# Issuing halo copies from the ScalarE queue, separating look-ahead depth from resident chunks, and computing the next image's scales earlier

A Trainium2 kernel in raw Bass, reviewed for correctness before it was run.

## The reference

~~~python
import numpy as np
import jax
import jax.numpy as jnp
def _softmax(x, axis=-1):
    return jax.nn.softmax(x, axis=axis)
def _gelu(x):
    return jax.nn.gelu(x, approximate=True)
def _silu(x):
    return jax.nn.silu(x)
def _sigmoid(x):
    return jax.nn.sigmoid(x)
def _layernorm(x, axis=-1, eps=1e-5):
    m = jnp.mean(x, axis=axis, keepdims=True)
    v = jnp.var(x, axis=axis, keepdims=True)
    return (x - m) / jnp.sqrt(v + eps)
def _scatter_add(tgt, idx, src, axis=0):
    return tgt.at[idx].add(src)
def _segment_sum(src, seg, n):
    return jax.ops.segment_sum(src, seg, n)
kernel_name = 'mk_conv_preact_d2_conv_nchw32_ba6612'
def setup_inputs(seed: int = 0):
    np.random.seed(seed)
    _w = jnp.asarray
    def _rec_inputs():
        import jax
        import jax.numpy as jnp
        _gk = jax.random.key(seed)
        x = -0.0001546 + 1 * jax.random.normal(jax.random.fold_in(_gk, 1), (8, 32, 512, 512), jnp.float32)
        return x
    x = _rec_inputs()
    def _L0_conv_setup():
        import jax, jax.numpy as jnp
        import numpy as np
        from jax import lax
        S_X = 0.05
        S_W = 0.01
        S_OUT = 0.1
        QMIN, QMAX = (-128.0, 127.0)
        N, C_IN, H, W = (16, 32, 512, 512)
        C_OUT, KH, KW = (32, 3, 3)
        def _quantize(v, scale):
            return jnp.clip(jnp.round(v / scale), QMIN, QMAX)
        key = jax.random.key(seed)
        kx, kw, kb = jax.random.split(key, 3)
        x = jax.random.normal(kx, (N, C_IN, H, W), dtype=jnp.float32)
        weight = jax.random.normal(kw, (C_OUT, C_IN, KH, KW), dtype=jnp.float32) * 0.02
        bias = jax.random.normal(kb, (C_OUT,), dtype=jnp.float32) * 0.1
        return {'x': x, 'weight': weight, 'bias': bias}
    _L0_conv_all = _L0_conv_setup()
    _L0_conv_in = {k: v for k, v in _L0_conv_all.items() if k in ('weight', 'bias', )}
    del _L0_conv_all
    def _L1_conv_setup():
        import jax, jax.numpy as jnp
        import numpy as np
        K = 5
        def _adaptive_pool_matrix(size: int, k: int) -> jnp.ndarray:
            P = np.zeros((k, size), np.float32)
            for i in range(k):
                s = i * size // k
                e = -(-(i + 1) * size // k)
                P[i, s:e] = 1.0 / (e - s)
            return jnp.asarray(P)
        key = jax.random.key(seed)
        k1, k2, k3 = jax.random.split(key, 3)
        B, Cin, Cout, H, W = (8, 32, 32, 256, 256)
        x = jax.random.normal(k1, (B, Cin, H, W), jnp.float32)
        conv_w = jax.random.normal(k2, (Cout, Cin), jnp.float32) * (1.0 / np.sqrt(Cin))
        conv_b = jax.random.normal(k3, (Cout,), jnp.float32) * 0.01
        return {'x': x, 'conv_w': conv_w, 'conv_b': conv_b}
    _L1_conv_all = _L1_conv_setup()
    _L1_conv_in = {k: v for k, v in _L1_conv_all.items() if k in ('conv_w', 'conv_b', )}
    del _L1_conv_all
    return {
        "x": x,
        "L0_conv_weight": _L0_conv_in["weight"],
        "L0_conv_bias": _L0_conv_in["bias"],
        "L1_conv_conv_w": _L1_conv_in["conv_w"],
        "L1_conv_conv_b": _L1_conv_in["conv_b"],
    }
def reference(x, L0_conv_weight, L0_conv_bias, L1_conv_conv_w, L1_conv_conv_b):
    import jax
    import jax.numpy as jnp
    def _L0_conv_ref(x, weight, bias):
        import jax, jax.numpy as jnp
        import numpy as np
        from jax import lax
        S_X = 0.05
        S_W = 0.01
        S_OUT = 0.1
        QMIN, QMAX = (-128.0, 127.0)
        N, C_IN, H, W = (16, 32, 512, 512)
        C_OUT, KH, KW = (32, 3, 3)
        def _quantize(v, scale):
            return jnp.clip(jnp.round(v / scale), QMIN, QMAX)
        x_q = _quantize(x, S_X)
        w_q = _quantize(weight, S_W)
        acc = lax.conv_general_dilated(x_q, w_q, window_strides=(1, 1), padding=((1, 1), (1, 1)), rhs_dilation=(1, 1), dimension_numbers=('NCHW', 'OIHW', 'NCHW'))
        out_fp = acc * (S_X * S_W) + bias[None, :, None, None]
        out_q = jnp.clip(jnp.round(out_fp / S_OUT), QMIN, QMAX)
        return out_q * S_OUT
    def _L1_conv_ref(x, conv_w, conv_b):
        import jax, jax.numpy as jnp
        import numpy as np
        K = 5
        def _adaptive_pool_matrix(size: int, k: int) -> jnp.ndarray:
            P = np.zeros((k, size), np.float32)
            for i in range(k):
                s = i * size // k
                e = -(-(i + 1) * size // k)
                P[i, s:e] = 1.0 / (e - s)
            return jnp.asarray(P)
        B, Cin, H, W = x.shape
        feat = jnp.einsum('bihw,oi->bohw', x, conv_w) + conv_b[None, :, None, None]
        C = feat.shape[1]
        Ph = _adaptive_pool_matrix(H, K)
        Pw = _adaptive_pool_matrix(W, K)
        filt = jnp.einsum('kh,bchw,lw->bckl', Ph, feat, Pw)
        pad = (K - 1) // 2
        if (K - 1) % 2 == 0:
            p = ((pad, pad), (pad, pad))
        else:
            p = ((pad + 1, pad), (pad + 1, pad))
        inp = feat.reshape(1, B * C, H, W)
        w = filt.reshape(B * C, 1, K, K)
        out = jax.lax.conv_general_dilated(inp, w, window_strides=(1, 1), padding=p, dimension_numbers=('NCHW', 'OIHW', 'NCHW'), feature_group_count=B * C)
        return out.reshape(B, C, H, W)
    def _gn(v, G=16, eps=1e-5):
        B_, C_, H_, W_ = v.shape
        g = v.reshape(B_, G, C_ // G, H_, W_)
        m = jnp.mean(g, axis=(2, 3, 4), keepdims=True)
        s = jnp.var(g, axis=(2, 3, 4), keepdims=True)
        return ((g - m) / jnp.sqrt(s + eps)).reshape(v.shape)
    def _ln_c(v, eps=1e-6):
        m = jnp.mean(v, axis=1, keepdims=True)
        s = jnp.var(v, axis=1, keepdims=True)
        return (v - m) / jnp.sqrt(s + eps)
    def _ln_t(v, eps=1e-5):
        m = jnp.mean(v, axis=-1, keepdims=True)
        s = jnp.var(v, axis=-1, keepdims=True)
        return (v - m) / jnp.sqrt(s + eps)
    def _to_tokens(v):
        B_, C_, H_, W_ = v.shape
        return v.reshape(B_, C_, H_ * W_).transpose(0, 2, 1)
    def _from_tokens(t, like):
        B_, C_, H_, W_ = like.shape
        return t.transpose(0, 2, 1).reshape(B_, C_, H_, W_)
    x = x + _L0_conv_ref(_gn(x), L0_conv_weight, L0_conv_bias)
    x = x + _L1_conv_ref(_gn(x), L1_conv_conv_w, L1_conv_conv_b)
    return x
_drawn_inputs = setup_inputs
def setup_inputs(seed=0):
    import zlib
    import numpy as np
    out = dict(_drawn_inputs(seed))
    spreads = {}
    factors = {}
    for name, (base, spread) in spreads.items():
        noise = np.random.default_rng([zlib.crc32(name.encode()), seed]).standard_normal(out[name].shape)
        drawn = base * np.exp(spread * noise) if base else spread * noise
        out[name] = jnp.asarray(drawn.astype(out[name].dtype))
    for name, factor in factors.items():
        out[name] = (out[name] * factor).astype(out[name].dtype)
    return out
~~~

## The kernel before

This version passed the check below.

Parts that the change does not touch are left out, as marked.

~~~python
from contextlib import ExitStack
import concourse.bass as bass
from concourse import mybir
ALU = mybir.AluOpType
ACT = mybir.ActivationFunctionType
AX = mybir.AxisListType
F32 = mybir.dt.float32
F16 = mybir.dt.float16
BF16 = mybir.dt.bfloat16
I8 = mybir.dt.int8
P = 128
C = 32
H = W = 512
Q = P // C
GROUP = 2
NBINS = 5
S_X, S_W, S_OUT = 0.05, 0.01, 0.1
EPS = 1e-5
JB = 8
B_CHUNKS = H // 4 // JB
X_SLOTS = 8
RESIDENT = 6
XQ_SLOTS = 3
WP = W + 2
ROWS_IN, ROWS_OUT = 64, 60
BLOCKS = -(-H // ROWS_OUT)
HW2 = W // 2
FP = HW2 + 2
STEPS = 8
XR_SLOTS = 3
FS = 64.0
def edges(i):
    return i * H // NBINS, -(-(i + 1) * H // NBINS)
SHARED = [edges(i + 1)[0] for i in range(NBINS - 1)]
MAINS = [(0 if i == 0 else SHARED[i - 1] + 1, H if i == NBINS - 1 else SHARED[i]) for i in range(NBINS)]
EDGE_J = [s // 4 for s in SHARED]
J_SEGS = []
for _i in range(NBINS):
    J_SEGS.append((0 if _i == 0 else EDGE_J[_i - 1] + 1, H // 4 if _i == NBINS - 1 else EDGE_J[_i]))
    if _i < NBINS - 1:
        J_SEGS.append((EDGE_J[_i], EDGE_J[_i] + 1))
NSEG = len(J_SEGS)
def stat_groups():
    out = []
    for c in range(B_CHUNKS):
        j = c * JB
        while j < (c + 1) * JB:
            seg = next(n for n, (a, b) in enumerate(J_SEGS) if a <= j < b)
            left = min(J_SEGS[seg][1], (c + 1) * JB) - j
            n = left if left <= 4 else (left + 1) // 2
            out.append((c, j, j + n, seg))
            j += n
    return out
GROUPS = stat_groups()
NG = len(GROUPS)
SEG_GROUPS = [[g for g, t in enumerate(GROUPS) if t[3] == n] for n in range(NSEG)]
NTUP = NBINS * NG + 1
class Consts:
    pass
def weights_and_masks(nc, ctx, k, w0, b0, w1, b1):
    def tmp(name, shape, dt):
        return ctx.enter_context(nc.sbuf_tensor(name, shape, dt))
    w0f = tmp("w0f", [P, C, 9], F32)
    w0q = tmp("w0q", [P, C, 9], I8)
    loaded = ctx.enter_context(nc.semaphore("weights_loaded"))
    zeroed = ctx.enter_context(nc.semaphore("tables_zeroed"))
    quantised = ctx.enter_context(nc.semaphore("weights_quantised"))
    pool_chain = ctx.enter_context(nc.semaphore("mask_chain"))
    chain = ctx.enter_context(nc.semaphore("weights_chain"))
    n_loads = 0
    with nc.Block() as block:
        @block.sync
        def _(sp):
            for r in range(Q):
                rows = slice(C * r, C * r + C)
                sp.dma_start(w0f[rows, :, :], w0.rearrange("o c h w -> c o (h w)")).then_inc(loaded, 16)
                sp.dma_start(k.w1t[rows, :], w1.rearrange("o c -> c o"), allow_slow_non_contiguous=True).then_inc(loaded, 16)
                sp.dma_start(k.b0col[rows, :], b0.rearrange("(o a) -> o a", a=1)).then_inc(loaded, 16)
                sp.dma_start(k.b1col[rows, :], b1.rearrange("(o a) -> o a", a=1)).then_inc(loaded, 16)
            sp.dma_start(k.b1row[0:1, :], b1.rearrange("(a o) -> a o", a=1)).then_inc(loaded, 16)
        @block.gpsimd
        def _(pool):
# ... lines 83 to 85 left out
            for q in range(Q):
                for e in range(GROUP):
                    pool.wait_ge(pool_chain, n)
                    m = k.same_group[:, :].rearrange("p (q g e) -> p q g e", q=Q, e=GROUP)
                    pool.affine_select(out=m, in_=m, compare_op=ALU.not_equal, fill=1.0 / (Q * GROUP),
                                       base=-(C * q + e), pattern=[[0, Q], [-GROUP, C // GROUP], [0, GROUP]],
                                       channel_multiplier=1).then_inc(pool_chain, 1)
                    n += 1
                pool.wait_ge(pool_chain, n)
                m = k.same_channel[:, :].rearrange("p (q c) -> p q c", q=Q)
                pool.affine_select(out=m, in_=m, compare_op=ALU.not_equal, fill=1.0, base=-C * q,
                                   pattern=[[0, Q], [-1, C]], channel_multiplier=1).then_inc(pool_chain, 1)
                n += 1
# ... lines 99 to 104 left out
        def _(dve):
# ... lines 106 to 114 left out
            for i in range(NBINS - 1):
                for r in range(Q):
                    row = 4 * EDGE_J[i] + r
                    rows = slice(C * r, C * r + C)
                    dve.memset(k.below[rows, i:i + 1], float(row < edges(i)[1]))
                    dve.memset(k.above[rows, i:i + 1], float(row >= edges(i + 1)[0]))
            for a in range(NBINS):
                for b in range(NBINS):
                    na, nb = edges(a)[1] - edges(a)[0], edges(b)[1] - edges(b)[0]
                    dve.memset(k.bin_weight[:, a, b:b + 1], 1.0 / (na * nb))
            for m, (lo, hi) in enumerate(((0, ROWS_IN), (2, ROWS_IN), (0, H + 2 - ROWS_OUT * (BLOCKS - 1)))):
                dve.memset(k.inside[:, m, :, :], 0.0)
            link(dve.memset(k.zrow[:, :], 0.0))
            for m, (lo, hi) in enumerate(((0, ROWS_IN), (2, ROWS_IN), (0, H + 2 - ROWS_OUT * (BLOCKS - 1)))):
                dve.memset(k.inside[0:2, m, :, ROWS_IN - hi:ROWS_IN - lo], 1.0)
            dve.wait_ge(quantised, 2)
            v = w0q[:, :, :].rearrange("p o (h w) -> p w h o", h=3)
            for rr in range(Q):
                rows = slice(C * rr, C * rr + C)
                for r in range(Q):
                    if abs(rr - r) <= 1:
                        dve.tensor_copy(k.w0main[rows, :, r, :], v[rows, :, rr - r + 1, :])
                if rr % 2 == 0:
                    dve.tensor_copy(k.w0edge[rows, :, 0, :], v[rows, :, 0, :])
                else:
                    dve.tensor_copy(k.w0edge[rows, :, Q - 1, :], v[rows, :, 2, :])
                dve.tensor_copy(k.wf[rows, rr, :], k.w1t[rows, :])
# ... lines 142 to 144 left out
class Counted:
    def __init__(self, nc, ctx):
        self.nc, self.ctx, self.made = nc, ctx, []
    def __call__(self, name):
        s = self.ctx.enter_context(self.nc.semaphore(name))
        self.made.append(s)
        return s
    def start(self, eng):
        for s in self.made:
# ... lines 154 to 156 left out
class GroupStatistics:
    LINKS = 9
    def __init__(self, nc, ctx, k, sem, name, width, ps):
        def tmp(n):
            return ctx.enter_context(nc.sbuf_tensor(f"{name}_{n}", [P, width], F32))
# ... lines 162 to 169 left out
    def vector_means(self, dve, t, own):
        dve.tensor_copy(self.own_mean[:, :], own[:, :, 0]).then_inc(self.given, 1)
    def vector_spread(self, dve, t, own):
        wait(dve, self.product_done, t * 2 + 1)
        self.link(dve, t, 1, dve.tensor_copy(self.mean[:, :], self.ps[:, 0, 0:self.width]))
        self.link(dve, t, 2, dve.tensor_tensor(self.spread[:, :], self.own_mean[:, :], self.mean[:, :], ALU.subtract))
        self.link(dve, t, 3, dve.tensor_tensor(self.spread[:, :], self.spread[:, :], self.spread[:, :], ALU.mult))
        dve.tensor_tensor(self.spread[:, :], self.spread[:, :], own[:, :, 1], ALU.add).then_inc(self.given, 1)
    def vector_variance(self, dve, t):
        wait(dve, self.product_done, t * 2 + 2)
        dve.tensor_scalar(self.spread[:, :], self.ps[:, 1, 0:self.width], EPS, None, ALU.add).then_inc(self.var_ready, 1)
# ... lines 181 to 186 left out
        self.link(dve, t, 8, dve.reciprocal(self.rstd[:, :], self.half[:, :]))
    def tensor(self, pe, t):
        for i, rhs in enumerate((self.own_mean, self.spread)):
            wait(pe, self.given, t * 2 + i + 1)
            pe.matmul(self.ps[:, i, 0:self.width], self.k.same_group[:, :], rhs[:, :], start=True, stop=True).then_inc(self.product_done, 1)
    def scalar(self, act, t):
        wait(act, self.var_ready, t + 1)
        act.activation(self.root[:, :], self.spread[:, :], ACT.Sqrt).then_inc(self.root_done, 1)
def quantised_conv(nc, nb, k, x, x1, own, sums):
    with ExitStack() as ctx:
        def sb(name, shape, dt):
            return ctx.enter_context(nc.sbuf_tensor(name, shape, dt))
        sem = Counted(nc, ctx)
        N = B_CHUNKS
        xt = sb("b_x", [P, X_SLOTS, JB, W], F32)
        xs = sb("b_stream", [P, 2, JB // 2, W], F32)
        x8 = sb("b_x8", [P, JB, W], I8)
        xq = sb("b_xq", [P, XQ_SLOTS, JB, WP], BF16)
        halo = sb("b_halo", [P, JB, WP], BF16)
        q8 = sb("b_q8", [P, 2, 4, W], I8)
        st_x = sb("b_stats_x", [P, N * JB, 6], F32)
        st = sb("b_stats", [P, NTUP, 6], F32)
        cols = sb("b_cols", [P, NBINS - 1, H // 4], F32)
        cm = sb("b_cm", [P, NBINS, NG, 2], F32)
        mv = sb("b_mv", [P, 2], F32)
        mv_x = sb("b_mv_x", [P, 1, 2], F32)
        gate = sb("b_gate", [P, 1], F32)
        seg = sb("b_seg", [P, NSEG, NBINS + NBINS - 1], F32)
        scale = sb("b_scale", [P, 1], F32)
        shift = sb("b_shift", [P, 1], F32)
        ps = ctx.enter_context(nc.psum_tensor("b_ps", [P, 3, 2, 512], F32))
        ps_g = ctx.enter_context(nc.psum_tensor("b_ps_g", [P, 2, 512], F32))
        x_loaded = [sem(f"b_x_loaded{s}") for s in range(X_SLOTS)]
        x1_stored = [ctx.enter_context(nc.semaphore(f"b_x1_stored{s}")) for s in range(X_SLOTS)]
        starter = sb("b_starter", [P, X_SLOTS], F32)
        stream_loaded = [sem(f"b_stream_loaded{s}") for s in range(2)]
        stream_read = [sem(f"b_stream_read{s}") for s in range(2)]
        halo_loaded = [sem(f"b_halo_loaded{s}") for s in range(2)]
        first_read = sem("b_first_read")
        rounded = sem("b_rounded")
        cast = sem("b_cast")
        conv_done = sem("b_conv_done")
        out_rounded = sem("b_out_rounded")
        added = sem("b_added")
        scales = sem("b_scales")
        padded = sem("b_padded")
        measured = sem("b_measured")
        chain = sem("b_chain")
        all_taken = sem("b_all_taken")
        aggregated = sem("b_aggregated")
        gs = GroupStatistics(nc, ctx, k, sem, "b_gs", 1, ps_g)
        LOAD = Q * 16
        G = 4
        STREAMED = N - RESIDENT
        def wait_stored(eng, s, n):
            eng.wait_ge(x1_stored[s], n + 16)
        xv = x.rearrange("b c (n j r) w -> b n r c j w", j=JB, r=4)
        x1v = x1.rearrange("b c (n j r) w -> b n r c j w", j=JB, r=4)
        def loads_at(b, n):
            return (b + 1) * (2 * LOAD) + (0 if n < RESIDENT else LOAD if n < RESIDENT + X_SLOTS else 2 * LOAD)
        def load_chunk(sp, b, n):
            s = n % X_SLOTS
            for r in range(Q):
                sp.dma_start(xt[C * r:C * r + C, s, :, :], xv[b, n, r, :, :, :]).then_inc(x_loaded[s], 16)
        TAKEN = [[RESIDENT + n] if n < STREAMED else [] for n in range(N)]
        for j in range(RESIDENT):
            TAKEN[min(N - 1, N - X_SLOTS + 3 + j)].append(j)
        block = ctx.enter_context(nc.Block())
        @block.sync
        def _(sp):
            sem.start(sp)
            wait(sp, padded, 1)
            for i, n in enumerate([*range(RESIDENT, N), *range(RESIDENT)]):
                if i >= X_SLOTS:
                    wait(sp, first_read, i - X_SLOTS + 1)
                load_chunk(sp, 0, n)
            def load_halo(b, n):
                base = 64 * (n % 2)
                top, low = slice(base, base + C), slice(base + C, base + 2 * C)
                s = n % XQ_SLOTS
                if n < N - 1:
                    wait(sp, cast, b * N + n + 2)
                else:
                    wait(sp, conv_done, b * (G * N) + G * (n - 1))
                done = halo_loaded[n % 2]
                above = k.zrow[P - C:P, :] if n == 0 else xq[P - C:P, (n - 1) % XQ_SLOTS, JB - 1, :]
                under = k.zrow[0:C, :] if n == N - 1 else xq[0:C, (n + 1) % XQ_SLOTS, 0, :]
                sp.dma_start(halo[top, 0, :], above).then_inc(done, 16)
                sp.dma_start(halo[top, 1:JB, :], xq[P - C:P, s, 0:JB - 1, :]).then_inc(done, 16)
                sp.dma_start(halo[low, 0:JB - 1, :], xq[0:C, s, 1:JB, :]).then_inc(done, 16)
                sp.dma_start(halo[low, JB - 1, :], under).then_inc(done, 16)
            def body(b, more):
                for n in range(N + 1):
                    m = n + X_SLOTS - 3
                    if RESIDENT <= m < N:
                        wait_stored(sp, m % X_SLOTS, b * (2 * LOAD) + (LOAD if m >= X_SLOTS else 0))
                        load_chunk(sp, b, m)
                    elif more and N <= m < N + RESIDENT:
                        wait_stored(sp, m % X_SLOTS, b * (2 * LOAD) + 2 * LOAD)
                        load_chunk(sp, b + 1, m - N)
                    if more and n < STREAMED:
                        for h in range(2):
                            wait(sp, stream_read[h], b * STREAMED + n)
                            for r in range(Q):
                                sp.dma_start(xs[C * r:C * r + C, h, :, :],
                                             xv[b + 1, RESIDENT + n, r, :, JB // 2 * h:JB // 2 * (h + 1), :]).then_inc(stream_loaded[h], 16)
                    if n < N:
                        load_halo(b, n)
            with sp.Fori(0, nb - 1) as b:
                body(b, True)
            body(nb - 1, False)
        @block.scalar
        def _(act):
            wait(act, padded, 1)
            def round_x(b, n):
                if n == 0:
                    wait(act, scales, b + 1)
                wait(act, x_loaded[n % X_SLOTS], loads_at(b, n))
                wait(act, cast, b * N + n)
                act.activation(x8[:, :, :], xt[:, n % X_SLOTS, :, :], ACT.Identity, bias=shift[:, :],
                               scale=scale[:, :]).then_inc(rounded, 1)
            def widen_x(b, n):
                wait(act, rounded, b * N + n + 1)
                wait(act, conv_done, b * (G * N) + G * max(0, n - 2))
                if n >= XQ_SLOTS:
                    wait(act, halo_loaded[n % 2], b * (N // 2 * 64) + (n - 2) // 2 * 64 + 64)
                act.activation(xq[:, n % XQ_SLOTS, :, 1:W + 1], x8[:, :, :], ACT.Identity).then_inc(cast, 1)
            def round_out(b, n, i):
                g = G * n + i
                wait(act, conv_done, b * (G * N) + g + 1)
                if i % 2 == 0:
                    wait(act, added, b * (2 * N) + max(0, g // 2 - 1))
                act.activation(q8[:, i // 2, 2 * (i % 2):2 * (i % 2) + 2, :], ps[:, g % 3, :, :], ACT.Identity,
                               bias=k.q_bias[:, :], scale=S_X * S_W / S_OUT).then_inc(out_rounded, 1)
            def body(b, more):
                for n in range(N + 2):
                    if n < N:
                        round_x(b, n)
                    if n >= 2:
                        round_out(b, n - 2, 0)
                        round_out(b, n - 2, 1)
                    if n < N:
                        widen_x(b, n)
                    if n >= 2:
                        round_out(b, n - 2, 2)
                        round_out(b, n - 2, 3)
                if more:
                    gs.scalar(act, b + 1)
            gs.scalar(act, 0)
            with act.Fori(0, nb - 1) as b:
                body(b, True)
            body(nb - 1, False)
        @block.tensor
        def _(pe):
            def body(b, more):
                for n in range(N):
                    base = 64 * (n % 2)
                    for i in range(G):
                        g = G * n + i
                        wait(pe, out_rounded, b * (G * N) + max(0, g - 2))
                        if i == 0:
                            wait(pe, cast, b * N + n + 1)
                        for j in range(2):
                            for d in range(3):
                                pe.matmul(ps[:, g % 3, j, :], k.w0main[:, d, :, :].rearrange("p r o -> p (r o)"),
                                          xq[:, n % XQ_SLOTS, 2 * i + j, d:d + W], start=(d == 0), stop=False)
                        if i == 0:
                            wait(pe, halo_loaded[n % 2], b * (N // 2 * 64) + (n // 2 + 1) * 64)
                        for j in range(2):
                            for d in range(3):
                                last = pe.matmul(ps[:, g % 3, j, :], k.w0edge[base:base + 64, d, :, :].rearrange("p r o -> p (r o)"),
                                                 halo[base:base + 64, 2 * i + j, d:d + W], start=False, stop=(d == 2))
                        last.then_inc(conv_done, 1)
                if more:
                    gs.tensor(pe, b + 1)
            gs.tensor(pe, 0)
            with pe.Fori(0, nb - 1) as b:
                body(b, True)
            body(nb - 1, False)
        @block.vector
        def _(dve):
            for s in range(XQ_SLOTS):
                dve.memset(xq[:, s, :, 0:1], 0.0)
                last = dve.memset(xq[:, s, :, W + 1:W + 2], 0.0)
            last.then_inc(padded, 1)
            TAIL = 2 + 2 * NSEG + 1
            def take(tile, n, j0, rows):
                for j in range(rows):
                    last = dve.bn_stats(st_x[:, n * JB + j0 + j, :], tile[:, j, :])
                return last
            def means(t):
                dve.bn_aggr(mv_x[:, 0, :], st_x[:, :, :]).then_inc(aggregated, 1)
                wait(dve, aggregated, t + 1)
                gs.vector_means(dve, t, mv_x)
            def new_scales(t):
                gs.vector_rstd(dve, t)
                gs.link(dve, t, 9, dve.tensor_scalar(scale[:, :], gs.rstd[:, :], 1.0 / S_X, None, ALU.mult))
                dve.scalar_tensor_tensor(shift[:, :], gs.mean[:, :], -1.0, scale[:, :], ALU.mult, ALU.mult).then_inc(scales, 1)
            def body(b, more):
                tail = [0]
                def link(ins):
                    tail[0] += 1
                    ins.then_inc(chain, 1)
                    wait(dve, chain, b * TAIL + tail[0])
                for n in range(N):
                    s = n % X_SLOTS
                    for m in TAKEN[n] if more else ():
                        if m < RESIDENT:
                            wait(dve, x_loaded[m], loads_at(b + 1, m))
                            last = take(xt[:, m, :, :], m, 0, JB)
                        else:
                            for h in range(2):
                                wait(dve, stream_loaded[h], b * (STREAMED * LOAD) + (m - RESIDENT + 1) * LOAD)
                                take(xs[:, h, :, :], m, JB // 2 * h, JB // 2).then_inc(stream_read[h], 1)
                    if more and n == N - 1:
                        last.then_inc(all_taken, 1)
                        wait(dve, all_taken, b + 1)
                        dve.memset(gate[:, :], 0.0)
                        means(b + 1)
                    for h in range(2):
                        g = 2 * n + h
                        wait(dve, out_rounded, b * (G * N) + 2 * g + 2)
                        rows = xt[:, s, 4 * h:4 * h + 4, :]
                        dve.scalar_tensor_tensor(rows, q8[:, h, :, :], S_OUT, rows, ALU.mult, ALU.add).then_inc(added, 1)
                    if more and n == N - 1:
                        gs.vector_spread(dve, b + 1, mv_x)
                    wait(dve, added, b * (2 * N) + 2 * n + 2)
                    for g, (cn, j0, j1, _) in enumerate(GROUPS):
                        if cn != n:
                            continue
                        a, z = j0 - n * JB, j1 - n * JB
                        for i, (lo, hi) in enumerate(MAINS):
                            dve.bn_stats(st[:, i * NG + g, :], xt[:, s, a:z, lo:hi])
                    for i in range(0, NBINS - 1, 2):
                        lo, step = SHARED[i], SHARED[i + 1] - SHARED[i]
                        last = dve.tensor_copy(cols[:, i:i + 2, n * JB:(n + 1) * JB],
                                               xt[:, s, :, lo:lo + step + 1:step].rearrange("p j i -> p i j"))
                    last.then_inc(measured, 1)
                if more:
                    gs.vector_variance(dve, b + 1)
                wait(dve, measured, b * N + N)
                link(dve.bn_stats(st[:, NTUP - 1, :], cols[:, :, :].rearrange("p i j -> p (i j)")))
                if more:
                    new_scales(b + 1)
                dve.memset(gate[:, :], 0.0)
                link(dve.bn_aggr(mv[:, :], st[:, :, :]))
                dve.tensor_copy(own[:, bass.ds(b, 1), :], mv[:, :].rearrange("p (a t) -> p a t", a=1))
                v = st[:, 0:NBINS * NG, :].rearrange("p n (t f) -> p n t f", f=3)
                link(dve.tensor_tensor(cm[:, :, :, :].rearrange("p i g t -> p (i g) t"), v[:, :, :, 0], v[:, :, :, 1], ALU.mult))
                for m, (j0, j1) in enumerate(J_SEGS):
                    g0, g1 = SEG_GROUPS[m][0], SEG_GROUPS[m][-1] + 1
                    link(dve.tensor_reduce(seg[:, m, 0:NBINS], cm[:, :, g0:g1, :], axis=AX.XY, op=ALU.add))
                    link(dve.tensor_reduce(seg[:, m, NBINS:], cols[:, :, j0:j1], axis=AX.X, op=ALU.add))
                dve.tensor_copy(sums[:, bass.ds(b, 1), :, :], seg[:, :, :].rearrange("p m (a i) -> p a m i", a=1))
                assert tail[0] == TAIL
            for i, n in enumerate([*range(RESIDENT, N), *range(RESIDENT)]):
                wait(dve, x_loaded[n % X_SLOTS], LOAD * (i // X_SLOTS + 1))
                last = take(xt[:, n % X_SLOTS, :, :], n, 0, JB).then_inc(first_read, 1)
            wait(dve, first_read, N)
            means(0)
            gs.vector_spread(dve, 0, mv_x)
            gs.vector_variance(dve, 0)
            new_scales(0)
            with dve.Fori(0, nb - 1) as b:
                body(b, True)
            body(nb - 1, False)
        @block.gpsimd
        def _(pool):
            def body(b):
                for n in range(N):
                    s = n % X_SLOTS
                    wait(pool, measured, b * N + n + 1)
                    for r in range(Q):
                        pool.dma_start(x1v[b, n, r, :, :, :], xt[C * r:C * r + C, s, :, :]).then_inc(x1_stored[s], 16)
            for s in range(X_SLOTS):
                pool.dma_start(starter[0:1, s:s + 1], x[0, 0, 0:1, 0:1]).then_inc(x1_stored[s], 16)
            with pool.Fori(0, nb) as b:
                body(b)
            for s in range(X_SLOTS):
                wait_stored(pool, s, nb * 2 * LOAD)
def statistics_of_x1(nc, nb, k, own, mean, rstd):
    with ExitStack() as ctx:
        sem = Counted(nc, ctx)
        ps = ctx.enter_context(nc.psum_tensor("s_ps", [P, 2, 512], F32))
        gs = GroupStatistics(nc, ctx, k, sem, "s_gs", nb, ps)
        kept = sem("s_kept")
        block = ctx.enter_context(nc.Block())
        @block.sync
        def _(sp):
            sem.start(sp)
        @block.tensor
        def _(pe):
            gs.tensor(pe, 0)
        @block.scalar
        def _(act):
            gs.scalar(act, 0)
        @block.vector
        def _(dve):
            gs.vector_means(dve, 0, own)
            gs.vector_spread(dve, 0, own)
            gs.vector_variance(dve, 0)
            gs.vector_rstd(dve, 0)
            dve.tensor_copy(rstd[:, :], gs.rstd[:, :])
            dve.tensor_copy(mean[:, :], gs.mean[:, :]).then_inc(kept, 1)
            wait(dve, kept, 1)
def filters(nc, nb, k, sums, mean, rstd, table_d, bias_d):
    lots = -(-nb // 4)
    with ExitStack() as ctx:
        def sb(name, shape, dt=F32):
            return ctx.enter_context(nc.sbuf_tensor(name, shape, dt))
        def sem(name):
            return ctx.enter_context(nc.semaphore(name))
        rows = sb("f_rows", [P, nb, NBINS, 2 * NBINS - 1])
        bins = sb("f_bins", [P, nb, NBINS, NBINS])
        pooled = sb("f_pooled", [P, nb, NBINS * NBINS])
# ... lines 502 to 507 left out
        ps = ctx.enter_context(nc.psum_tensor("f_ps", [P, 3, 512], F32))
# ... lines 509 to 524 left out
        def _(dve):
# ... lines 526 to 531 left out
            for i in range(NBINS):
# ... lines 533 to 536 left out
                if i > 0:
                    link(dve.scalar_tensor_tensor(rows[:, :, i, :], sums[:, :, 2 * i - 1, :], k.above[:, i - 1:i],
                                                  rows[:, :, i, :], ALU.mult, ALU.add))
            link(dve.tensor_copy(bins[:, :, :, :], rows[:, :, :, 0:NBINS]))
# ... lines 541 to 550 left out
            for lot in range(lots):
                n = min(4, nb - 4 * lot) * C
                link(dve.tensor_scalar(fl[0:n, lot, :], ps[0:n, 1, 32 * lot:32 * lot + 25], FS, k.b1col[0:n, :], ALU.mult, ALU.add))
                link(dve.tensor_copy(split[0:n, lot, 0, :], fl[0:n, lot, :]))
# ... lines 555 to 575 left out
        def _(sp):
            sp.wait_ge(tables_ready, 1)
            for lot in range(lots):
                n = min(4, nb - 4 * lot)
                for a in range(2):
                    sp.dma_start(table_d[4 * lot:4 * lot + n, a, :, :, :].rearrange("b o t m -> b o (t m)"),
# ... lines 582 to 585 left out
def depthwise(nc, nb, k, x1, rstd, table_d, bias_d, out):
    with ExitStack() as ctx:
        def sb(name, shape, dt):
            return ctx.enter_context(nc.sbuf_tensor(name, shape, dt))
        def sem(name):
            return ctx.enter_context(nc.semaphore(name))
# ... lines 592 to 598 left out
        cps = ctx.enter_context(nc.psum_tensor("c_cps", [P, 2, 8, P], F32))
        tps = ctx.enter_context(nc.psum_tensor("c_tps", [P, 2, 4, HW2], F32))
# ... lines 601 to 605 left out
        zh_done, zl_done = sem("c_zh_done"), sem("c_zl_done")
        conv_done, fh_done, fl_done = sem("c_conv_done"), sem("c_fh_done"), sem("c_fl_done")
        band_done, summed = sem("c_band_done"), sem("c_summed")
        N = BLOCKS
        TILES = N * STEPS
        assert TILES % XR_SLOTS == 0
        last_rows = H - ROWS_OUT * (N - 1)
        def valid(i):
            return (2 if i == 0 else 0), min(ROWS_IN, H + 2 - ROWS_OUT * i)
        def rows_out(i):
            return min(ROWS_OUT, H - ROWS_OUT * i)
        x1v = x1.rearrange("b c h (q w) -> b q c h w", q=Q)
        block = ctx.enter_context(nc.Block())
        @block.sync
        def _(sp):
# ... lines 621 to 634 left out
            with sp.Fori(0, nb) as b:
                load_x1(b, 0)
                sp.wait_ge(conv_done, b * TILES)
                sp.dma_start(bias[0:2, :], bias_d[b, :, :]).then_inc(bias_loaded, 16)
                sp.wait_ge(band_done, b * TILES)
# ... lines 640 to 645 left out
                for i in range(N + 1):
                    for s in range(STEPS):
                        if i >= 1:
                            load_xr(b, i - 1, s)
                        if i + 1 < N and s == 2:
                            load_x1(b, i + 1)
        @block.gpsimd
# ... lines 653 to 668 left out
        def taken(part):
            return slice(64 * (part // 2) + part % 2, 64 * (part // 2) + 64, 2)
        def ready(eng, b, i):
            eng.wait_ge(x1_loaded, b * (N * Q * 16) + (i + 1) * (Q * 16))
            if i in (0, N - 1):
                eng.wait_ge(zero_rows, b * 2 + (1 if i == 0 else 2))
        def convert_order(i, s):
            out = []
            if 1 <= i < N and s < 2:
                out.append((i, 2 + s))
            if i + 1 < N and s >= STEPS - 2:
                out.append((i + 1, s - (STEPS - 2)))
            return out
        @block.scalar
        def _(act):
            def high(b, i, part):
                ready(act, b, i)
                if i == 0:
                    act.wait_ge(conv_done, b * TILES)
                else:
                    act.wait_ge(conv_done, b * TILES + STEPS * (i - 1) + 4 * (part // 2 + 1))
                act.activation(z[:, 0, part // 2, part % 2, :, :], xt[:, ::-1, taken(part)], ACT.Identity,
                               scale=rs[:, :]).then_inc(zh_done, 1)
            act.wait_ge(cleared, 1)
            with act.Fori(0, nb) as b:
# ... lines 694 to 696 left out
                for i in range(N):
                    act.wait_ge(band_done, b * TILES + max(0, STEPS * (i - 1)))
                    for s in range(STEPS):
                        for blk, part in convert_order(i, s):
                            high(b, blk, part)
                        act.wait_ge(conv_done, b * TILES + STEPS * i + s + 1)
                        dst = feat[:, i % 2, 0, :, 1:FP - 1].rearrange("p o (q j) -> p o q j", q=Q)[:, :, :, 8 * s:8 * s + 8]
                        act.activation(dst, cps[:, s % 2, :, :].rearrange("p j (q o) -> p o q j", q=Q), ACT.Identity).then_inc(fh_done, 1)
        @block.vector
        def _(dve):
            def low(b, i, part):
                dve.wait_ge(zh_done, b * (4 * N) + 4 * i + part + 1)
                dve.scalar_tensor_tensor(z[:, 1, part // 2, part % 2, :, :], xt[:, ::-1, taken(part)], rs[:, :],
                                         z[:, 0, part // 2, part % 2, :, :], ALU.mult, ALU.subtract).then_inc(zl_done, 1)
            dve.wait_ge(cleared, 1)
            with dve.Fori(0, nb) as b:
# ... lines 713 to 718 left out
                for part in range(4):
                    low(b, 0, part)
                for i in range(N + 1):
                    for s in range(STEPS):
                        if i == N - 2 and s == 3:
                            dve.wait_ge(zl_done, b * (4 * N) + 4 * (N - 1))
                            dve.memset(xt[:, valid(N - 1)[1]:, :], 0.0).then_inc(zero_rows, 1)
                        for blk, part in convert_order(i, s):
                            if blk == N - 1 and part == 0:
                                dve.wait_ge(zero_rows, b * 2 + 2)
                            low(b, blk, part)
                        if i < N:
                            dve.wait_ge(fh_done, b * TILES + STEPS * i + s + 1)
# ... lines 732 to 746 left out
        def _(pe):
            wh = k.wh[:, :, :].rearrange("p q o -> p (q o)")
            wl = k.wl[:, :, :].rearrange("p q o -> p (q o)")
            def pointwise(b, i, s):
                if s % 4 == 0:
                    pe.wait_ge(zl_done, b * (4 * N) + 4 * i + 2 * (s // 4 + 1))
                if i == 0 and s == 0:
                    pe.wait_ge(bias_loaded, b * 16 + 16)
                pe.wait_ge(fl_done, b * TILES + max(0, STEPS * i + s - 1))
                m = 1 if i == 0 else 2 if i == N - 1 else 0
                inside = k.inside[:, m, :, :].rearrange("p a h -> p (a h)")
                flat = cps[:, s % 2, :, :].rearrange("p j n -> p (j n)")
                for h in range(2):
                    pe.matmul(flat[:, 512 * h:512 * h + 512], inside, bias[:, :], start=True, stop=False)
                    for j in range(4 * h, 4 * h + 4):
# ... lines 762 to 765 left out
                        last = pe.matmul(dst, zl, wh, start=False, stop=(j % 4 == 3))
                last.then_inc(conv_done, 1)
            def banded(b, i, s):
                if s == 0:
                    pe.wait_ge(fl_done, b * TILES + STEPS * (i + 1))
                if i == 0 and s % 2 == 0:
                    pe.wait_ge(t_loaded[s // 2], b * 32 + 32)
                pe.wait_ge(summed, b * TILES + max(0, STEPS * i + s - 1))
# ... lines 774 to 788 left out
def conv_preact_2(nc, x, w0, b0, w1, b1, out):
    nb = x.shape[0]
    x1 = nc.dram_tensor("x1_scratch", [nb, C, H, W], F32).ap()
    table_d = nc.dram_tensor("table_scratch", [nb, 2, C, 2, P * 6], F16).ap()
    bias_d = nc.dram_tensor("bias_scratch", [nb, 2, 512], F16).ap()
    with ExitStack() as ctx:
        def sb(name, shape, dt):
            return ctx.enter_context(nc.sbuf_tensor(name, shape, dt))
# ... lines 797 to 809 left out
        k.below = sb("below", [P, NBINS - 1], F32)
        k.above = sb("above", [P, NBINS - 1], F32)
        k.bin_weight = sb("bin_weight", [P, NBINS, NBINS], F32)
        k.inside = sb("inside", [P, 3, 2, ROWS_IN], F16)
        k.zrow = sb("zrow", [P, WP], BF16)
        own = sb("own", [P, nb, 2], F32)
        mean = sb("mean", [P, nb], F32)
# ... lines 817 to 819 left out
        with nc.sbuf_tensor("sums", [P, nb, NSEG, 2 * NBINS - 1], F32) as sums:
# ... lines 821 to 824 left out
_INS = ["x", "L0_conv_weight", "L0_conv_bias", "L1_conv_conv_w", "L1_conv_conv_b"]
_OUTS = [((8, 32, 512, 512), "float32")]
def kernel(**inputs):
# ... lines 828 to 833 left out
    for name in _INS:
        a = _np.ascontiguousarray(inputs[name])
        arrays[f"in_{name}_dram"] = a
        args.append(nc.dram_tensor(f"in_{name}_dram", a.shape, _mybir.dt.from_np(a.dtype), kind="ExternalInput").ap())
    for i, (shape, dtype) in enumerate(_OUTS):
        dt = _mybir.dt.from_np(_np.dtype(dtype))
        args.append(nc.dram_tensor(f"out_{i}_dram", shape, dt, kind="ExternalOutput").ap())
    conv_preact_2(nc, *args)
    r = _run(nc, [arrays], core_ids=[0])
    got = tuple(r.results[0][f"out_{i}_dram"] for i in range(len(_OUTS)))
    return got[0]
~~~

## The change

The quantised convolution keeps slots of x in SBUF, streams the remaining chunks of the next image for its group statistics, and copies halo rows between partitions for the row-crossing taps. The change moves the halo copies from the sync queue to the ScalarE queue, right after the casts that produce their data, so that x prefetch no longer waits behind them. It also separates the number of chunks loaded ahead (`AHEAD = 6`) from the number whose statistics are read in place (`RESIDENT = 4`). With that split the next image's statistics finish one chunk earlier, and its scales are ready before the tail reductions.

~~~diff
--- before.py
+++ after.py
@@ -18,9 +18,10 @@
 EPS = 1e-5
 JB = 8
 B_CHUNKS = H // 4 // JB
 X_SLOTS = 8
-RESIDENT = 6
+AHEAD = 6
+RESIDENT = 4
 XQ_SLOTS = 3
 WP = W + 2
 ROWS_IN, ROWS_OUT = 64, 60
 BLOCKS = -(-H // ROWS_OUT)
@@ -242,57 +243,40 @@
             eng.wait_ge(x1_stored[s], n + 16)
         xv = x.rearrange("b c (n j r) w -> b n r c j w", j=JB, r=4)
         x1v = x1.rearrange("b c (n j r) w -> b n r c j w", j=JB, r=4)
         def loads_at(b, n):
-            return (b + 1) * (2 * LOAD) + (0 if n < RESIDENT else LOAD if n < RESIDENT + X_SLOTS else 2 * LOAD)
+            return (b + 1) * (2 * LOAD) + (0 if n < AHEAD else LOAD if n < AHEAD + X_SLOTS else 2 * LOAD)
         def load_chunk(sp, b, n):
             s = n % X_SLOTS
             for r in range(Q):
                 sp.dma_start(xt[C * r:C * r + C, s, :, :], xv[b, n, r, :, :, :]).then_inc(x_loaded[s], 16)
         TAKEN = [[RESIDENT + n] if n < STREAMED else [] for n in range(N)]
         for j in range(RESIDENT):
-            TAKEN[min(N - 1, N - X_SLOTS + 3 + j)].append(j)
+            TAKEN[N - X_SLOTS + 3 + j].append(j)
         block = ctx.enter_context(nc.Block())
         @block.sync
         def _(sp):
             sem.start(sp)
             wait(sp, padded, 1)
-            for i, n in enumerate([*range(RESIDENT, N), *range(RESIDENT)]):
+            for i, n in enumerate([*range(AHEAD, N), *range(AHEAD)]):
                 if i >= X_SLOTS:
                     wait(sp, first_read, i - X_SLOTS + 1)
                 load_chunk(sp, 0, n)
-            def load_halo(b, n):
-                base = 64 * (n % 2)
-                top, low = slice(base, base + C), slice(base + C, base + 2 * C)
-                s = n % XQ_SLOTS
-                if n < N - 1:
-                    wait(sp, cast, b * N + n + 2)
-                else:
-                    wait(sp, conv_done, b * (G * N) + G * (n - 1))
-                done = halo_loaded[n % 2]
-                above = k.zrow[P - C:P, :] if n == 0 else xq[P - C:P, (n - 1) % XQ_SLOTS, JB - 1, :]
-                under = k.zrow[0:C, :] if n == N - 1 else xq[0:C, (n + 1) % XQ_SLOTS, 0, :]
-                sp.dma_start(halo[top, 0, :], above).then_inc(done, 16)
-                sp.dma_start(halo[top, 1:JB, :], xq[P - C:P, s, 0:JB - 1, :]).then_inc(done, 16)
-                sp.dma_start(halo[low, 0:JB - 1, :], xq[0:C, s, 1:JB, :]).then_inc(done, 16)
-                sp.dma_start(halo[low, JB - 1, :], under).then_inc(done, 16)
             def body(b, more):
                 for n in range(N + 1):
                     m = n + X_SLOTS - 3
-                    if RESIDENT <= m < N:
+                    if AHEAD <= m < N:
                         wait_stored(sp, m % X_SLOTS, b * (2 * LOAD) + (LOAD if m >= X_SLOTS else 0))
                         load_chunk(sp, b, m)
-                    elif more and N <= m < N + RESIDENT:
+                    elif more and N <= m < N + AHEAD:
                         wait_stored(sp, m % X_SLOTS, b * (2 * LOAD) + 2 * LOAD)
                         load_chunk(sp, b + 1, m - N)
                     if more and n < STREAMED:
                         for h in range(2):
                             wait(sp, stream_read[h], b * STREAMED + n)
                             for r in range(Q):
                                 sp.dma_start(xs[C * r:C * r + C, h, :, :],
                                              xv[b + 1, RESIDENT + n, r, :, JB // 2 * h:JB // 2 * (h + 1), :]).then_inc(stream_loaded[h], 16)
-                    if n < N:
-                        load_halo(b, n)
             with sp.Fori(0, nb - 1) as b:
                 body(b, True)
             body(nb - 1, False)
         @block.scalar
@@ -310,8 +294,23 @@
                 wait(act, conv_done, b * (G * N) + G * max(0, n - 2))
                 if n >= XQ_SLOTS:
                     wait(act, halo_loaded[n % 2], b * (N // 2 * 64) + (n - 2) // 2 * 64 + 64)
                 act.activation(xq[:, n % XQ_SLOTS, :, 1:W + 1], x8[:, :, :], ACT.Identity).then_inc(cast, 1)
+            def load_halo(b, n):
+                base = 64 * (n % 2)
+                top, low = slice(base, base + C), slice(base + C, base + 2 * C)
+                s = n % XQ_SLOTS
+                if n < N - 1:
+                    wait(act, cast, b * N + n + 2)
+                else:
+                    wait(act, conv_done, b * (G * N) + G * (n - 1))
+                done = halo_loaded[n % 2]
+                above = k.zrow[P - C:P, :] if n == 0 else xq[P - C:P, (n - 1) % XQ_SLOTS, JB - 1, :]
+                under = k.zrow[0:C, :] if n == N - 1 else xq[0:C, (n + 1) % XQ_SLOTS, 0, :]
+                act.dma_start(halo[top, 0, :], above).then_inc(done, 16)
+                act.dma_start(halo[top, 1:JB, :], xq[P - C:P, s, 0:JB - 1, :]).then_inc(done, 16)
+                act.dma_start(halo[low, 0:JB - 1, :], xq[0:C, s, 1:JB, :]).then_inc(done, 16)
+                act.dma_start(halo[low, JB - 1, :], under).then_inc(done, 16)
             def round_out(b, n, i):
                 g = G * n + i
                 wait(act, conv_done, b * (G * N) + g + 1)
                 if i % 2 == 0:
@@ -326,8 +325,12 @@
                         round_out(b, n - 2, 0)
                         round_out(b, n - 2, 1)
                     if n < N:
                         widen_x(b, n)
+                        if n >= 1:
+                            load_halo(b, n - 1)
+                        if n == N - 1:
+                            load_halo(b, n)
                     if n >= 2:
                         round_out(b, n - 2, 2)
                         round_out(b, n - 2, 3)
                 if more:
@@ -397,9 +400,9 @@
                         else:
                             for h in range(2):
                                 wait(dve, stream_loaded[h], b * (STREAMED * LOAD) + (m - RESIDENT + 1) * LOAD)
                                 take(xs[:, h, :, :], m, JB // 2 * h, JB // 2).then_inc(stream_read[h], 1)
-                    if more and n == N - 1:
+                    if more and n == N - 2:
                         last.then_inc(all_taken, 1)
                         wait(dve, all_taken, b + 1)
                         dve.memset(gate[:, :], 0.0)
                         means(b + 1)
@@ -407,10 +410,12 @@
                         g = 2 * n + h
                         wait(dve, out_rounded, b * (G * N) + 2 * g + 2)
                         rows = xt[:, s, 4 * h:4 * h + 4, :]
                         dve.scalar_tensor_tensor(rows, q8[:, h, :, :], S_OUT, rows, ALU.mult, ALU.add).then_inc(added, 1)
+                    if more and n == N - 2:
+                        gs.vector_spread(dve, b + 1, mv_x)
                     if more and n == N - 1:
-                        gs.vector_spread(dve, b + 1, mv_x)
+                        new_scales(b + 1)
                     wait(dve, added, b * (2 * N) + 2 * n + 2)
                     for g, (cn, j0, j1, _) in enumerate(GROUPS):
                         if cn != n:
                             continue
@@ -421,14 +426,12 @@
                         lo, step = SHARED[i], SHARED[i + 1] - SHARED[i]
                         last = dve.tensor_copy(cols[:, i:i + 2, n * JB:(n + 1) * JB],
                                                xt[:, s, :, lo:lo + step + 1:step].rearrange("p j i -> p i j"))
                     last.then_inc(measured, 1)
-                if more:
-                    gs.vector_variance(dve, b + 1)
+                    if more and n == N - 2:
+                        gs.vector_variance(dve, b + 1)
                 wait(dve, measured, b * N + N)
                 link(dve.bn_stats(st[:, NTUP - 1, :], cols[:, :, :].rearrange("p i j -> p (i j)")))
-                if more:
-                    new_scales(b + 1)
                 dve.memset(gate[:, :], 0.0)
                 link(dve.bn_aggr(mv[:, :], st[:, :, :]))
                 dve.tensor_copy(own[:, bass.ds(b, 1), :], mv[:, :].rearrange("p (a t) -> p a t", a=1))
                 v = st[:, 0:NBINS * NG, :].rearrange("p n (t f) -> p n t f", f=3)
@@ -438,9 +441,9 @@
                     link(dve.tensor_reduce(seg[:, m, 0:NBINS], cm[:, :, g0:g1, :], axis=AX.XY, op=ALU.add))
                     link(dve.tensor_reduce(seg[:, m, NBINS:], cols[:, :, j0:j1], axis=AX.X, op=ALU.add))
                 dve.tensor_copy(sums[:, bass.ds(b, 1), :, :], seg[:, :, :].rearrange("p m (a i) -> p a m i", a=1))
                 assert tail[0] == TAIL
-            for i, n in enumerate([*range(RESIDENT, N), *range(RESIDENT)]):
+            for i, n in enumerate([*range(AHEAD, N), *range(AHEAD)]):
                 wait(dve, x_loaded[n % X_SLOTS], LOAD * (i // X_SLOTS + 1))
                 last = take(xt[:, n % X_SLOTS, :, :], n, 0, JB).then_inc(first_read, 1)
             wait(dve, first_read, N)
             means(0)
~~~

## The check

The check is the build for the chip, then a run in the instruction-level simulator with its race detector on. The run must end, and the outputs must be finite and agree with the reference within bounds. The ways it can end:

A. it passes
B. a data race: two accesses to the same memory (SBUF, PSUM or DRAM) that nothing orders, a PSUM bank conflict among them
C. a semaphore race: a wait that different increments can meet, or an increment or clear that is not ordered with a wait and can change what the wait sees
D. deadlock or hang: instructions wait on each other for ever, whether the build finds the cycle, the simulator stops, or the run times out
E. NaN or inf turns up in an output or on the way
F. wrong values: finite, but they differ from the reference by more than the check allows
G. a read of memory that was never written or still holds another tile's data, or an access out of bounds
H. the build refuses the kernel: no space, an operand or instruction that the hardware rules do not allow, or a check of the builder such as low-precision accumulation
I. the chip stops the program with an error

## The review, before the run

Sizes: N = 16 chunks, X_SLOTS = 8, AHEAD = 6, RESIDENT = 4, STREAMED = 12, LOAD = 64.

**Highest risk: slots of `xt` at the start of image 0.** The first pass loads chunks in the order 6..15, 0..5. Load i waits for `first_read >= i - 7`, so the last one (i = 15) waits only for 8 reads. Those are chunks 6..13. Chunk 14 (i = 8, slot 6) and chunk 15 (i = 9, slot 7) may still be waiting to be read by `take`.

SP then enters `body(0, True)`.
- At n = 0, m = 5 loads no chunk. The stream part waits for `stream_read[h]` at 0, which imposes nothing.
- At n = 1, m = 6, and `wait_stored(sp, 6, 0)` needs `x1_stored[6] >= 16`.
- The pool's starter DMA supplies that 16, and pool issues it with no earlier wait.
- `load_chunk(sp, 0, 6)` then writes slot 6. At n = 2, chunk 7 writes slot 7 in the same way.

Nothing orders these writes after the DVE `bn_stats` reads of chunks 14 and 15, or after the DMAs that loaded those chunks.

The old code was ordered by a side effect. At n = 0 SP ran `load_halo(0, 0)`, with `wait(sp, cast, b * N + n + 2)`. Cast 2 needs `rounded`, which needs `scales`, which follows `wait(dve, first_read, N)`. Moving the halo to ScalarE removed SP's only path to first_read 16. The DMA page of the Trainium skill says DMAs on one queue are not ordered in completion, so queue order does not help, and it could not order a DVE read anyway.

Real timing may be kind, because queued loads can delay the overwrite past the read. The happens-before edge is still absent. The third load's increments of `x_loaded[6]` are likewise unordered with DVE's wait for the second load. That is a semaphore symptom of the same hole, but the memory write precedes the increment.

For b >= 1 the same load waits for b·128 + 16, which includes the store of the previous image's chunk 14, so it is ordered. For m >= 8 the wait covers the store of chunk m − 8, so it is safe.

**Halo on ScalarE.** `load_halo(b, n - 1)` follows `widen_x(b, n)` and waits for its cast. That cast waited for the convolution of chunk n − 3, the previous user of the same halo half. The last halo waits for conv_done 56. PE group 55 needs out_rounded 53, and ACT has issued 54 by then, so there is no deadlock. xq slot reuse is covered by conv_done and the halo wait in `widen_x`.

**Statistics split.** Streams cover chunks 4..15 at DVE n = 0..11. Residents 0..3 are read at n = 11..14, so `st_x` is complete at N − 2 and `last` is the take of chunk 3. `stream_loaded` counts 12·64 per image on both sides. `loads_at` and the loading loops all use AHEAD, so slot counts agree: four loads per slot by the end of `body(0, True)`.

**Earlier scales.** `vector_spread` at n = 14 waits for PE's product, which follows chunk 15's convolution. Group 63 needs out_rounded 61, and that rounding needs added 29. DVE has already posted 30, so it progresses. ACT's last rounding also needs 30. The square root then follows `var_ready` from the end of n = 14. `new_scales` at n = 15 follows out_rounded 64, hence after `round_x(b, 15)` read the old scale and shift. Link numbers 1..9 stay in order, and TAIL is unchanged.

**Space, PSUM, numerics.** No buffer grows. `ps` takes six banks and `ps_g` two, as before. The formulas are unchanged, and the final x1 stores are still awaited.

Least trust: SP's loads of chunks 6 and 7 for image 0, guarded only by the starter increment.

Chances: A 9%, B 74%, C 11%, D 2%, E 0.5%, F 2%, G 0.5%, H 0.5%, I 0.5%.

Forecast: B.

## The result

The version failed with a data race.

~~~text
RaceCondition: Single-core race (core 0)
WRITE(b_x) without proper synchronization with prior op READ(b_x) which is DVE instruction #160, but this WRITE is only synchronized with DVE instructions through #159. The current op is SDMA packets on HWDGE queue of SP (qSPDynamicHW) engines 0,1,2,3,4,5,6,7,8,9,10,11,12,13,14,15 (#89 on engine 0).
Prior Instruction I-4235 : DVE BNStats wait:S[b_x_loaded6]>=129 out=[dt.float32@b_stats_x_set+672:[[768, 128], [1, 6]]] in=[dt.float32@b_x_set+24576:[[32768, 128], [1, 512]]] 
Current Instruction I-410 :  SP DMACopy out=[dt.float32@b_x_set+24576:[[32768, 32], [512, 8], [1, 512]], R64[SP_bcreg0_lo:SP_bcreg0_hi]] in=[dt.float32@in_x_dram_set:R[SP_tmp_408][[262144, 32], [2048, 8], [1, 512]], R64[SP_bcreg0_lo:SP_bcreg0_hi]] queue=qSPDynamicHW mode=Copy oob_is_err=True cce_op=AluOpType.bypass single_packet=False ant_dge_precooked=True  update:S[b_x_loaded6]+=16
~~~

## The repair

A later version passed the same check. Against the failing version:

~~~diff
--- before.py
+++ after.py
@@ -263,25 +263,28 @@
                 load_chunk(sp, 0, n)
             def body(b, more):
                 for n in range(N + 1):
                     m = n + X_SLOTS - 3
                     if AHEAD <= m < N:
                         wait_stored(sp, m % X_SLOTS, b * (2 * LOAD) + (LOAD if m >= X_SLOTS else 0))
                         load_chunk(sp, b, m)
                     elif more and N <= m < N + AHEAD:
                         wait_stored(sp, m % X_SLOTS, b * (2 * LOAD) + 2 * LOAD)
+                        if m == N:
+                            sp.nop()
                         load_chunk(sp, b + 1, m - N)
                     if more and n < STREAMED:
                         for h in range(2):
                             wait(sp, stream_read[h], b * STREAMED + n)
                             for r in range(Q):
                                 sp.dma_start(xs[C * r:C * r + C, h, :, :],
                                              xv[b + 1, RESIDENT + n, r, :, JB // 2 * h:JB // 2 * (h + 1), :]).then_inc(stream_loaded[h], 16)
+            wait(sp, first_read, N - AHEAD)
             with sp.Fori(0, nb - 1) as b:
                 body(b, True)
             body(nb - 1, False)
         @block.scalar
         def _(act):
             wait(act, padded, 1)
             def round_x(b, n):
                 if n == 0:
                     wait(act, scales, b + 1)
~~~

## Which parts matter

Each of these was run through the same check:

- only the part of the repair at lines 272 to 272 (from `load_chunk(sp, b + 1, m - N)`) of the failing version: failed with a data race, as before
- only the part of the repair at lines 279 to 279 (from `with sp.Fori(0, nb - 1) as b:`) of the failing version: passed the check

## Why

**The lines.** Before image 0, SP fills the slots of `xt` in the order `[*range(AHEAD, N), *range(AHEAD)]`, that is chunks 6..15 and then 0..5. Chunk 14 is load i = 8 and goes to slot 6. Chunk 15 is i = 9 and goes to slot 7. Each load with i >= 8 waits for `first_read` at i - X_SLOTS + 1, so the last one (i = 15) waits for 8. Eight reads are those of chunks 6..13. They do not include the reads of chunks 14 and 15.

SP then enters `body`. At n = 0, m = 5, which loads no chunk, and the stream waits of that step ask for 0. At n = 1, m = 6, the only guard is `wait_stored(sp, m % X_SLOTS, b * (2 * LOAD) + (LOAD if m >= X_SLOTS else 0))`. For b = 0 it asks for 16 of `x1_stored[6]`. The pool's starter DMA supplies that 16 and issues it without waiting for any read. `load_chunk(sp, b, m)` then overwrites slot 6 with chunk 6.

**The message.** The read is at `b_x_set+24576`, and 24576 = 6·8·512, so it is row 0 of slot 6. Its wait is `S[b_x_loaded6]>=129`. The code's `LOAD * (i // X_SLOTS + 1)` gives 128 for i = 8; the extra one presumably comes from the counter helpers, which are among the lines left out. So the read is the first `bn_stats` of chunk 14. The writer is an SP DMA into the same slot with a register-held source address, which fits the load in the loop body. The other loop load into slot 6, m = 14, waits for the store of chunk 6, so m = 6 in image 0 is the one left unordered.

"Only synchronized with DVE instructions through #159" agrees with the count. SP's last DVE wait was for the eighth read, that of chunk 13, and the next DVE instruction, #160, is the first read of chunk 14.

**What the old version had.** The first-pass order and the starter were the same, since RESIDENT was also 6. But SP ran `load_halo(0, 0)` at n = 0, which waits for cast 2. Cast 2 follows `scales`, and `scales` follows `wait(dve, first_read, N)`. That wait ordered the slot reuse as a by-product. Moving the halo copies to ScalarE removed it from SP.

**The repair.** `wait(sp, first_read, N - AHEAD)` before the loop makes SP wait for 10 reads, which are exactly chunks 6..15, the second use of slots 6 and 7 among them. DVE reads each chunk only after waiting for its load, so the wait also puts the overwrite after the DMAs that filled those slots. It restores a real dependency and does not merely silence the check. Run alone, it passed.

The `sp.nop()` under `if m == N` has nothing to do with the fault. Run alone, it failed with a data race as before, and the wait passed without it. No run shows what it is good for.

**Slot 7.** The tool names only slot 6, and slot 7 (chunk 15 read, chunk 7 written at n = 2) is in fact ordered. At n = 1, after it has issued the load of chunk 6, SP runs `wait(sp, stream_read[h], b * STREAMED + n)`, which for image 0 asks for 1. DVE posts that in its loop body, after `wait(dve, first_read, N)`. The wait comes too late for chunk 6 but in time for chunk 7.

**Not settled.** Whether the simulated values would have come out wrong is not shown.

## On a chip

The ordering is missing on a chip too: if chunk 6 landed in slot 6 before VectorE had read chunk 14, image 0's statistics would mix in the wrong rows. This rests on the code and on the Trainium skill's DMA page, by which sharing a queue does not order completion; no chip run is shown, and the loads queued ahead may make the bad timing rare.

## The review in hindsight

The review forecast the right ending and named the exact access pair: the reload of chunk 6 into slot 6 against the `bn_stats` reads of chunk 14. The deciding step was to count the last `first_read` wait as 8 reads, "Those are chunks 6..13", and then to ask what SP still waits for before `load_chunk(sp, 0, 6)`. It found only the starter's 16.

It also traced why the old version passed, through `load_halo(0, 0)`, `cast`, `scales` and `first_read`. That identified the move of the halo copies, and not the split of AHEAD from RESIDENT, as the cause. The tool's "through #159" matches its count. One part was wrong: chunk 7 does not overwrite slot 7 "in the same way". The review checked the stream wait at n = 0 but not the one at n = 1, which asks for `stream_read[h]` at 1 and so orders the load at n = 2 after every first read. The halo wait was therefore not "SP's only path to first_read 16", but the only one that came before the load of chunk 6.

## What to carry to other kernels

When a wait moves from one engine's queue to another, list everything the old engine did after it, and find for each later write the wait that now orders it. A wait placed for one buffer may have been protecting a different one.
Check the first trip of a loop separately: a wait that a starter has already credited does not hold back the first reuse, so look for another wait that orders that reuse after the prologue's own readers. Count how many prologue reads the last wait really covers.
